# A change to a kernel

A Trainium2 kernel in raw Bass. Each change is traced through the code before it is run; then its result is given, and at the end why.

## The inputs

From the reference program:

~~~python
kernel_name = 'mk_vit_tower_d2_tok_img768_r4_566277'
~~~

The reference program's inputs, by name, type and shape:

~~~text
x: float32 [32, 3, 96, 96]
L0_tok_W: float32 [192, 768]
L0_tok_b: float32 [192]
L0_attn_W_q: float32 [192, 192]
L0_attn_W_k: float32 [192, 192]
L0_attn_W_v: float32 [192, 192]
L0_ffn_input_ids: int32 [1, 512]
L0_ffn_gate_w: float32 [192, 8]
L0_ffn_gate_bias: float32 [8]
L0_ffn_w1: float32 [8, 192, 768]
L0_ffn_w2: float32 [8, 768, 192]
L0_ffn_w3: float32 [8, 192, 768]
L0_ffn_w1s: float32 [192, 768]
L0_ffn_w2s: float32 [768, 192]
L0_ffn_w3s: float32 [192, 768]
L1_attn_Wq: float32 [192, 192]
L1_attn_Wk: float32 [192, 192]
L1_attn_Wv: float32 [192, 192]
L1_attn_Wu: float32 [192, 192]
L1_attn_Wg: float32 [36, 192]
L1_attn_Wo: float32 [192, 192]
L1_attn_prior_mu: float32 [1, 1, 12, 16]
L1_attn_prior_log_tau: float32 [1, 1, 12, 1]
L1_ffn_shared_gate: float32 [192, 384]
L1_ffn_shared_up: float32 [192, 384]
L1_ffn_shared_down: float32 [384, 192]
L1_ffn_routed_gate: float32 [3, 192, 384]
L1_ffn_routed_up: float32 [3, 192, 384]
L1_ffn_routed_down: float32 [3, 384, 192]
L1_ffn_router_w: float32 [192, 3]
L1_ffn_routing_bias: float32 [3]
~~~

## The kernel

This version passes the check below. Parts that the changes do not touch are left out, as marked.

~~~python
from contextlib import ExitStack
import concourse.bass as bass
from concourse import mybir
F32 = mybir.dt.float32
F32R = mybir.dt.float32r
I32 = mybir.dt.int32
ALU = mybir.AluOpType
ACT = mybir.ActivationFunctionType
AX = mybir.AxisListType
IMAGES, CHANNELS, SIDE, PATCH = 32, 3, 96, 16
SEQ = (SIDE // PATCH) ** 2
TOK = IMAGES * SEQ
D = 192
P = 128
TILES = TOK // P
CH = 3
CHW = TOK // CH
# ... lines 18 to 23 left out
HALF = D // 2
# ... lines 25 to 29 left out
E0, F0 = 8, 768
# ... lines 31 to 33 left out
WT = 256
WORKS = (PICKS * TOK - E0) // WT + E0
SLOTS = WORKS * WT
FULL = -(-TOK // WT)
LIMIT = 10.0
SILU_LIMIT = 9.999546021312976
NWA = 3 * D + E0 + E1P
EPS = 1e-5
LN_TILES = (((0, 4), (4, 7), (7, 9)),) + (((0, 3), (3, 6), (6, 9)),) * 3
LN_BANKS = (((5, 6), (7, 0), (1, 4)), ((4, 5), (4, 5), (7, 4)), ((0, 1), (6, 7), (0, 1)), ((3, 4), (0, 1), (7, 4)))
# ... lines 44 to 49 stand in the diff
C_TRI = C_MASK + GW
C_COS = C_TRI + GW
C_SIN = C_COS + HD
C_T = C_SIN + HD
C_RT = C_T + 1
C_NRT = C_RT + 1
C_LOW = C_NRT + 1
C_BEFORE = C_LOW + E0 * E0
# ... lines 58 to 80 left out
class Moe:
    def __init__(self, experts, width):
        self.works = experts + 1
        self.width = width
        self.fc = width // P
        self.cols = 4 * width + self.fc * D
# ... lines 87 to 99 left out
def tower(nc, patches, tokw, consts, rows, wa, l1w, wo, moe0w, moe0d, moe1w, xs, ys, out):
    with ExitStack() as ctx:
# ... lines 102 to 105 left out
        bank = [ctx.enter_context(nc.psum_tensor(f"bank{i}", [P, 512], F32)) for i in range(8)]
        H = sb("H", [P, TILES, D])
# ... lines 108 to 153 left out
        W0 = []
        with r1a:
            for b in range(2):
                W0.append(dict(
                    stage=sb(f"stage{b}", [P, 4 * F0], F32, r1a),
                    h=sb(f"w0h{b}", [P, 2, F0], F32R, r1a), l=sb(f"w0l{b}", [P, 2, F0], F32R, r1a),
                    t=sb(f"w0t{b}", [P, 2, F0], F32R, r1a), down=sb(f"w0d{b}", [P, MOE0.fc, D], F32, r1a)))
            with ExitStack() as s:
                zero = sb("zero", [P, ZW], F32, s)
            XR = [sb(f"XR{b}", [P, WT // P, 256], F32, r1a) for b in range(2)]
            XWh = [sb(f"XWh{b}", [P, 2 * WT], F32R, r1a) for b in range(2)]
            XWl = [sb(f"XWl{b}", [P, 2 * WT], F32R, r1a) for b in range(2)]
            YO = [sb(f"YO{b}", [P, WT // P, D], F32, r1a) for b in range(2)]
# ... lines 167 to 179 left out
            with ExitStack() as s:
                A0 = dict(s=[sb(f"a0s{b}", [P, CHW], F32, s) for b in range(2)],
# ... lines 182 to 233 left out
        x_T, x_hi, x_lo, y_done = (sem(s) for s in ("x_T", "x_hi", "x_lo", "y_done"))
# ... lines 235 to 258 left out
        PBLK = [(2 * j, min(2 * j + 2, TILES)) for j in range(5)]
        @block.sync
        def _(sp):
# ... lines 262 to 268 left out
            sp.dma_start(W0[0]["stage"][:, 0:2 * NWA], wa).then_inc(ld_stage[0], 16)
            sp.dma_start(W0[1]["stage"][:, 0:2 * QKVG], l1w).then_inc(ld_stage[1], 16)
# ... lines 271 to 273 left out
            sp.dma_start(W0[0]["stage"][:], moe0w[0]).then_inc(ld_stage[0], 16)
            sp.dma_start(W0[0]["down"].rearrange("p a b -> p (a b)"), moe0d[0]).then_inc(ld_w2[0], 16)
# ... lines 276 to 281 left out
            experts = {}
# ... lines 283 to 288 left out
            def load_down(n):
                if n >= 2:
                    sp.wait_ge(S["down_ready"], 9 + 2 * (n - 2))
                sp.dma_start(W0[n % 2]["down"].rearrange("p a b -> p (a b)"), moe0d[bass.ds(
                    experts[n], 1)].rearrange("e p c -> (e p) c")).then_inc(ld_w2[n % 2], 16)
# ... lines 294 to 317 left out
            for c in range(CH):
                sp.wait_ge(moe_sems[1]["acc_done"], last + 3 * (c + 1))
                sp.dma_start(out.rearrange("(t p) d -> p t d", p=P)[:, 3 * c:3 * c + 3, :],
                             H[:, 3 * c:3 * c + 3, :]).then_inc(stored, 16)
            sp.wait_ge(stored, 16 * CH)
        def moe_pe(pe, m, W, A, S, n, odd, first, after=None):
            FC = m.fc
            def gate_up(c):
                if c == 0:
                    pe.wait_ge(S["w_lo"], n * m.pieces + m.pieces)
                for fc in range(FC):
                    par = ((3 * odd + c) * FC + fc) % 2
                    if not (first and c == 0 and fc < 2):
                        pe.wait_ge(S["h_ready"], n * (3 * FC) + (c * FC + fc - 1))
# ... lines 332 to 337 left out
                    last.then_inc(S["gu_ready"], 1)
            def down(nn, o, c):
                q = (o * 3 + c) % 2
                pe.wait_ge(S["hl_ready"], nn * (3 * FC) + (c + 1) * FC)
                for t in range(3):
                    d = 9 * nn + 3 * c + t
                    if d >= 4:
                        pe.wait_ge(S["acc_done"], d - 3)
# ... lines 346 to 354 left out
                    last.then_inc(S["down_ready"], 1)
# ... lines 356 to 385 left out
        def moe_weights_act(act, m, W, S, L, n, odd, i, used, n_pairs):
            if i == 0:
                act.wait_ge(L[odd], n_pairs)
                if used is not None:
                    act.wait_ge(S["down_ready"], used)
            src, hi = split_hi_piece(m, W, odd, i)
            nc.scalar.activation(hi, src, ACT.Copy).then_inc(S["w_hi"], 1)
        def moe_weights_pool(pool, m, W, S, n, odd, pieces=None):
            for i in range(m.pieces) if pieces is None else pieces:
# ... lines 395 to 397 left out
                src, hi, dst = split_lo_piece(m, W, odd, i)
                nc.gpsimd.tensor_tensor(dst, src, hi.bitcast(F32), ALU.subtract).then_inc(S["w_lo"], 1)
        def moe_act(act, m, W, A, S, L, n, odd, first, last, n_pairs, after=None):
            FC = m.fc
            for c in range(CH):
                for fc in range(FC):
                    par = ((3 * odd + c) * FC + fc) % 2
                    k1 = c * FC + fc + 1
                    act.wait_ge(S["gu_ready"], n * (3 * FC) + k1)
                    if not (first and k1 <= 2):
                        act.wait_ge(S["h_ready"], n * (3 * FC) + (k1 - 2))
                    nc.scalar.activation(A["s"][par][:], bank[par][:, 0:CHW], ACT.Silu).then_inc(S["silu_ready"], 1)
# ... lines 410 to 417 left out
        def moe_high(act, m, A, S, n, odd, k):
# ... lines 419 to 421 left out
            act.wait_ge(S["h_ready"], n * (3 * FC) + (k + 1))
# ... lines 423 to 430 left out
        def moe_acc(dve, m, S, n, c, weight):
            for t in range(3):
                tile = 3 * c + t
                dve.wait_ge(S["down_ready"], n * 9 + (tile + 1))
                if weight is None:
                    nc.vector.tensor_tensor(H[:, tile, :], bank[4 + (9 * n + tile) % 4][:, 0:D], H[:, tile, :],
                                            ALU.add).then_inc(S["acc_done"], 1)
                else:
                    dve.wait_ge(S["acc_done"], n * 9 + (tile - 8))
                    nc.vector.scalar_tensor_tensor(
                        out=H[:, tile, :], in0=bank[4 + (9 * n + tile) % 4][:, 0:D], scalar=weight(tile),
                        in1=H[:, tile, :], op0=ALU.mult, op1=ALU.add).then_inc(S["acc_done"], 1)
        def moe_dve(dve, m, A, S, n, odd, first, weight, before, after=None):
            FC = m.fc
            for c in range(CH):
                for fc in range(FC):
                    par = ((3 * odd + c) * FC + fc) % 2
                    k1 = c * FC + fc + 1
                    dve.wait_ge(S["gu_ready"], n * (3 * FC) + k1)
                    dve.wait_ge(S["silu_ready"], n * (3 * FC) + k1)
                    if not (first and k1 <= 2):
                        dve.wait_ge(S["hl_ready"], n * (3 * FC) + (k1 - 2))
                    nc.vector.tensor_tensor(A["hf"][par][:], bank[2 + par][:, 0:CHW], A["s"][par][:],
                                            ALU.mult).then_inc(S["h_ready"], 1)
# ... lines 455 to 460 left out
                elif c > 0:
                    moe_acc(dve, m, S, n, c - 1, weight)
        FC0 = MOE0.fc
        S0, S1 = moe_sems
        def e_operands(n, c, w, cols):
            ws = [w["h"][cols], w["l"][cols], w["h"][cols], w["t"][cols], w["t"][cols]]
            if c is not None:
                xc = slice(c * CHW, (c + 1) * CHW)
                xpart = [X01h[:, xc], X01h[:, xc], X01l[:, xc], X2h[:, xc], X2l[:, xc]]
            else:
                h, l = XWh[n], XWl[n]
                xpart = [h[:, 0:WT], h[:, 0:WT], l[:, 0:WT], h[:, WT:2 * WT], l[:, WT:2 * WT]]
# ... lines 473 to 475 left out
        def e_silu(fc, width, routed):
            return bank[gate_bank(fc, True)][:, 0:width] if routed else A0["s"][fc % 2][:, 0:width]
        def e_gate_up(pe, q, n, par, c, units=range(MOE0.fc)):
            width = WT if c is None else CHW
            if units[0] == 0:
                if c is None:
                    pe.wait_ge(x_lo, n)
                pe.wait_ge(S0["w_lo"], n * 4 + 4)
            for fc in units:
                if c is not None or (isinstance(n, int) and n == 1 and fc < 2):
                    if not (isinstance(q, int) and q == 0 and fc < 2):
                        pe.wait_ge(S0["silu_ready"], q * FC0 + (fc - 1))
                elif not (isinstance(n, int) and n == 1 and fc == 2):
                    pe.wait_ge(S0["h_ready"], q * FC0 + (fc - 2))
                if not (isinstance(q, int) and q == 0 and fc < 2):
                    pe.wait_ge(S0["clip_ready"], q * FC0 + (fc - 1))
                for mat in range(2):
                    for i, (x, w) in enumerate(e_operands(par, c, W0[par], (slice(0, P), mat,
                                                                            slice(fc * P, fc * P + P)))):
                        b = 2 + fc % 2 if mat else gate_bank(fc, c is None)
                        last = nc.tensor.matmul(bank[b][:, 0:width], w, x, start=(i == 0), stop=(i == 4))
                last.then_inc(S0["gu_ready"], 1)
        def e_down(pe, q, qpar, n, par, shared, loaded):
            pe.wait_ge(S0["h_ready"], q * FC0 + FC0)
# ... lines 500 to 522 stand in the diff
                    last = nc.tensor.transpose(bank[6][:, half * WT + t * P:half * WT + (t + 1) * P],
                                               XR[par][:, t, half * P:(half + 1) * P], ident)
            last.then_inc(x_T, 1)
        def e_split_act(act, n, par, i, staged, q):
            if i == 0:
                act.wait_ge(ld_stage[par], staged)
                if q is not None:
                    act.wait_ge(S0["gu_ready"], q * FC0)
            mat, two = i // 2, i % 2
            nc.scalar.activation(W0[par]["t" if two else "h"][:, mat, :],
                                 W0[par]["stage"][:, (2 * mat + two) * F0:(2 * mat + two + 1) * F0],
                                 ACT.Copy).then_inc(S0["w_hi"], 1)
        def e_split_low(engine, eng, n, par):
            for i in range(4):
                eng.wait_ge(S0["w_hi"], n * 4 + (i + 1))
                if i or not isinstance(n, int) or n:
                    eng.wait_ge(S0["w_lo"], n * 4 + i)
                mat, two = i // 2, i % 2
                src = W0[par]["stage"][:, (2 * mat + two) * F0:(2 * mat + two + 1) * F0]
                if two:
                    dst = W0[par]["t"][64:P, mat, :]
                    ins = engine.tensor_tensor(dst, src[64:P], dst.bitcast(F32), ALU.subtract)
                else:
                    ins = engine.tensor_tensor(W0[par]["l"][:, mat, :], src, W0[par]["h"][:, mat, :].bitcast(F32),
                                               ALU.subtract)
                ins.then_inc(S0["w_lo"], 1)
        def e_act(act, q, width, following, rows, store, between={}):
            routed = width == WT
            for fc in range(FC0):
                act.wait_ge(S0["gu_ready"], q * FC0 + (fc + 1))
                if not routed and not (isinstance(q, int) and q == 0 and fc < 2):
                    act.wait_ge(S0["h_ready"], q * FC0 + (fc - 1))
                nc.scalar.activation(e_silu(fc, width, routed), bank[gate_bank(fc, routed)][:, 0:width],
                                     ACT.Silu).then_inc(S0["silu_ready"], 1)
                if following is not None and 1 <= fc <= 4:
                    e_split_act(act, *following[:2], fc - 1, *following[2:])
                if store is not None and fc == 5:
                    e_store(act, *store)
                if fc in between:
                    between[fc]()
            if rows is not None:
                n, par, used = rows
                act.wait_ge(x_T, n)
                if used is not None:
                    act.wait_ge(S0["gu_ready"], used)
                nc.scalar.activation(XWh[par][:], bank[6][:], ACT.Copy).then_inc(x_hi, 1)
        def e_store(act, n, par):
# ... lines 570 to 587 stand in the diff
                n, par = rows
                dve.wait_ge(x_hi, n)
                nc.vector.tensor_tensor(XWl[par][:], bank[6][:], XWh[par][:].bitcast(F32),
# ... lines 591 to 607 stand in the diff
                if (k, c) == (0, 0):
                    pe.wait_ge(ld_const, 16)
                pe.wait_ge(ln_y, 3 * k + c + 1)
                t0, t1 = LN_TILES[k][c]
                for half in range(2):
                    for t in range(t0, t1):
                        last = nc.tensor.transpose(bank[LN_BANKS[k][c][half]][:, (t - t0) * P:(t - t0 + 1) * P],
                                                   Y[:, t, half * P:(half + 1) * P], ident)
                last.then_inc(ln_xt, 1)
            def embed(j, tiles):
                t0, t1 = PBLK[j]
                if tiles[0] == t0:
                    pe.wait_ge(ld_patch[j], 16)
                n = (t1 - t0) * P
                pb = patch[:, t0 * P * PATCH_K:t1 * P * PATCH_K].rearrange("p (k n) -> p k n", n=n)
                for t in tiles:
                    for k in range(PATCH_K):
                        last = nc.tensor.matmul(bank[j][:, (t - t0) * D:(t - t0 + 1) * D],
                                                pb[:, k, (t - t0) * P:(t - t0 + 1) * P], tokw_sb[:, k, :],
                                                start=(k == 0), stop=(k == PATCH_K - 1))
                if tiles[-1] == t1 - 1:
# ... lines 629 to 634 left out
            def project_qk(b, j):
                g0, g1 = BATCHES[b]
                n = (g1 - g0) * GW
                for i in range(4):
                    a, dst = i * HALF, ring(j + i)
                    for k, (x, w) in enumerate(terms(wa3, wcols2(a, a + HALF), slice(g0 * GW, g1 * GW))):
                        last = nc.tensor.matmul(dst[0:HALF, 0:n], w, x, start=(k == 0), stop=(k == 4))
                    last.then_inc(proj_done, 1)
            def project_v(b, j):
                for i, a in enumerate(range(*BATCHES[b], 2)):
                    dst = ring(j + i)
                    for g in range(a, min(a + 2, GROUPS)):
                        for k, (x, w) in enumerate(terms(wa3, wcols2(2 * D, 3 * D), slice(g * GW, (g + 1) * GW))):
                            last = nc.tensor.matmul(dst[0:GW, (g - a) * D:(g - a + 1) * D], x, w, start=(k == 0),
# ... lines 649 to 677 left out
            def back(b):
                pe.wait_ge(a0_oc, 2 * b + 2)
                for t0, t1, at in BACK[2 * b:2 * b + 2]:
                    for t in range(t0, t1):
                        for half in range(2):
                            last = nc.tensor.transpose(
                                bank[at][:, (t - t0) * D + half * HALF:(t - t0) * D + (half + 1) * HALF],
                                oT[:, half, t * P:(t + 1) * P], ident[0:HALF, 0:HALF])
                    last.then_inc(a0_back, 1)
            def router(col, width, tiles, z):
                for t in tiles:
                    for i, (x, w) in enumerate(terms(wa3, wcols2(col, col + width), slice(t * P, (t + 1) * P))):
                        last = nc.tensor.matmul(bank[6][:, t * width:(t + 1) * width], x, w, start=(i == 0),
# ... lines 691 to 726 left out
            pe.wait_ge(ln_lo, 8)
            e_gate_up(pe, 0, 0, 0, 0, range(1))
            pe.wait_ge(a0_add, 6)
            e_gate_up(pe, 0, 0, 0, 0, range(1, 2))
            router(3 * D, E0, range(0, 3), rt_z)
            transposes(1, 1)
            pe.wait_ge(ln_lo, 9)
# ... lines 734 to 755 stand in the diff
                    e_rows(pe, n + 1, 1 - par, x_loaded)
                if w2_loaded is not None:
                    e_down(pe, n + 1, 1 - par, n - 1, 1 - par, False, w2_loaded)
            e_pe(1, 1, 32, None)
            e_pe(2, 0, 64, 16)
            e_pe(3, 1, 64, 32)
            e_pe(4, 0, 96, 32)
# ... lines 763 to 767 left out
            e_down(pe, WORKS + 2, 0, WORKS, 0, False, 8 * WORKS + 16)
# ... lines 769 to 771 left out
            def chain(i):
# ... lines 773 to 787 left out
                elif kind == "et":
# ... lines 789 to 791 left out
                for g in range(g0, g1):
# ... lines 793 to 796 left out
                    elif kind == "et":
# ... lines 798 to 804 left out
            for g in range(GROUPS):
                if g == 3:
                    transposes(2, 1)
                elif g == 5:
                    pe.wait_ge(l1_out, 8)
                    transposes(2, 2)
                pe.wait_ge(ln_lo, 12 + 2 * -(-min((g + 1) * GW, TOK) // CHW) if g != 6 else 18)
# ... lines 812 to 908 left out
            for n in range(MOE1.works):
                down = moe_pe(pe, MOE1, W1, A1, S1, n, n % 2, n == 0, router1 if n == 0 else None)
            down(E1, E1 % 2, 2)
        @block.scalar
        def _(act):
# ... lines 914 to 917 left out
            def high(k, c):
                act.wait_ge(ln_xt, 3 * k + c + 1)
                t0, t1 = LN_TILES[k][c]
                for x, b in zip((X01h, X2h), LN_BANKS[k][c]):
                    nc.scalar.activation(x[:, t0 * P:t1 * P], bank[b][:, 0:(t1 - t0) * P], ACT.Copy).then_inc(ln_hi, 1)
            def split_weights(s, wh, w2, n):
                act.wait_ge(ld_stage[s], 16)
                nc.scalar.activation(wh[:], W0[s]["stage"][:, 0:n], ACT.Copy).then_inc(split_hi, 1)
                nc.scalar.activation(w2[:], W0[s]["stage"][:, n:2 * n], ACT.Copy).then_inc(split_hi, 1)
# ... lines 927 to 972 left out
            e_split_act(act, 0, 0, 0, 32, None)
# ... lines 974 to 977 left out
            for i in range(1, 3):
                e_split_act(act, 0, 0, i, 32, None)
# ... lines 980 to 984 left out
            for i in range(2):
                projected_v(2, i)
            e_split_act(act, 0, 0, 3, 32, None)
            mixed_out(1)
            turned_out(2)
            high(1, 0)
            mixed_out(2)
# ... lines 992 to 1012 stand in the diff
            e_act(act, 4, WT, (3, 1, 48, 4), (3, 1, 24), None)
            e_act(act, 5, WT, (4, 0, 64, 5), (4, 0, 30), (1, 1))
            e_act(act, 6, WT, (5, 1, 64, 6), (5, 1, 36), (2, 0))
            with act.Fori(0, (WORKS - 6) // 2, 1) as i:
                e_act(act, i * 2 + 7, WT, (i * 2 + 6, 0, i * 16 + 80, i * 2 + 7), (i * 2 + 6, 0, i * 12 + 42),
                      (i * 2 + 3, 1))
                e_act(act, i * 2 + 8, WT, (i * 2 + 7, 1, i * 16 + 80, i * 2 + 8), (i * 2 + 7, 1, i * 12 + 48),
                      (i * 2 + 4, 0))
            e_act(act, WORKS + 1, WT, (WORKS, 0, 8 * WORKS + 32, WORKS + 1), (WORKS, 0, FC0 * (WORKS + 1)),
                  (WORKS - 3, 1))
            e_act(act, WORKS + 2, WT, None, None, (WORKS - 2, 0))
# ... lines 1024 to 1048 left out
            def head_copies(g):
                if g >= 2:
                    act.wait_ge(l1_A, 3 * (g - 1))
                elif g == 0:
# ... lines 1053 to 1146 left out
        def _(pool):
# ... lines 1148 to 1163 left out
            pool.wait_ge(S0["w_lo"], 4)
# ... lines 1165 to 1188 left out
            def rotate(j):
# ... lines 1190 to 1194 left out
                for i in range(2):
                    a, b = i * hh, (1 - i) * hh
                    table = const[0:GW, C_SIN + a:C_SIN + a + hh].unsqueeze(1).unsqueeze(1)
                    nc.gpsimd.tensor_tensor(B4[:, :, :, a:a + hh], src[:, :, :, b:b + hh],
                                            table.to_broadcast([GW, n, 2 * HEADS, hh]), ALU.mult).then_inc(l1_rb, 1)
# ... lines 1200 to 1253 left out
        def _(dve):
            own = Steps(dve, dve_step)
            def statistics(k, c):
                t0, t1 = LN_TILES[k][c]
                for t in range(t0, t1):
                    own.step(nc.vector.bn_stats(stat[:, t, :], H[:, t, :]))
                own.settle()
                for t in range(t0, t1):
                    own.step(nc.vector.bn_aggr(mv[:, t, :], stat[:, t, :]))
                own.settle()
                nc.vector.tensor_scalar(ve[:, t0:t1], mv[:, t0:t1, 1], EPS, None, ALU.add).then_inc(ln_var, 1)
            def normal(k, c):
                t0, t1 = LN_TILES[k][c]
                dve.wait_ge(ln_sd, 3 * k + c + 1)
                own.link(nc.vector.reciprocal(rstd[:, t0:t1], sd[:, t0:t1]))
                for t in range(t0, t1):
                    own.step(nc.vector.tensor_scalar(Y[:, t, 0:D], H[:, t, :], mv[:, t, 0:1], rstd[:, t:t + 1],
                                                     ALU.subtract, ALU.mult))
                own.settle()
                nc.vector.tensor_copy(Y[:, t0:t1, D:256], Y[:, t0:t1, P:D]).then_inc(ln_y, 1)
            def low(k, c):
                t0, t1 = LN_TILES[k][c]
                for i, (xl, xh) in enumerate(((X01l, X01h), (X2l, X2h))):
                    dve.wait_ge(ln_hi, 6 * k + 2 * c + i + 1)
                    nc.vector.tensor_tensor(xl[:, t0 * P:t1 * P], bank[LN_BANKS[k][c][i]][:, 0:(t1 - t0) * P],
                                            xh[:, t0 * P:t1 * P].bitcast(F32), ALU.subtract).then_inc(ln_lo, 1)
            def compare(keys, E):
                shape = [P, TILES, E, E]
                r = keys.rearrange("p (t e) -> p t e", e=E)
                other, mine = r.unsqueeze(2).to_broadcast(shape), r.unsqueeze(3).to_broadcast(shape)
                k0 = rk[0][:, 0:TILES * E * E].rearrange("p (t e j) -> p t e j", e=E, j=E)
                k1 = rk[1][:, 0:TILES * E * E].rearrange("p (t e j) -> p t e j", e=E, j=E)
                low = const[:, C_LOW:C_LOW + E0 * E0].rearrange("p (e j) -> p e j", j=E0)[:, 0:E, 0:E]
                own.step(nc.vector.tensor_tensor(k0, other, mine, ALU.is_gt))
                own.link(nc.vector.tensor_tensor(k1, other, mine, ALU.is_equal))
                own.link(nc.vector.tensor_tensor(k1, k1, low.unsqueeze(1).to_broadcast(shape), ALU.mult))
                own.link(nc.vector.tensor_tensor(k0, k0, k1, ALU.add))
                own.link(nc.vector.tensor_reduce(rt[5][:, 0:TILES * E].rearrange("p (t e) -> p t e", e=E), k0, AX.X,
                                                 ALU.add))
            def share(sc, E, comb_out, clip):
                rnk = rt[5][:, 0:TILES * E]
                own.link(nc.vector.scalar_tensor_tensor(out=rnk, in0=rnk, scalar=1.5, in1=sc, op0=ALU.is_lt,
                                                        op1=ALU.mult))
# ... lines 1297 to 1300 left out
                own.link(nc.vector.tensor_tensor(comb_out, rnk.rearrange("p (t e) -> p t e", e=E),
                                                 rsum[1][:].unsqueeze(2).to_broadcast([P, TILES, E]), ALU.mult))
            def pair(b, t0, t1):
                return bank[b][:, 0:(t1 - t0) * D].rearrange("p (t d) -> p t d", d=D)
            dve.wait_ge(ld_row, 16)
            bias = row[:, R_TOKB:R_TOKB + D].unsqueeze(1)
            def embedded(j):
                t0, t1 = PBLK[j]
                dve.wait_ge(tok_done, j + 1)
                own.step(nc.vector.tensor_tensor(H[:, t0:t1, :], pair(j, t0, t1), bias.to_broadcast([P, t1 - t0, D]),
# ... lines 1311 to 1322 left out
            def divide(b):
# ... lines 1324 to 1329 left out
                nc.vector.tensor_tensor(pm, pm, rr[:, g0:g1].unsqueeze(2).to_broadcast([GW, n, GW]),
                                        ALU.mult).then_inc(a0_p, 1)
            def attended(b):
                for i in range(2 * b, 2 * b + 2):
                    t0, t1, at = BACK[i]
                    dve.wait_ge(a0_back, i + 1)
                    nc.vector.tensor_tensor(H[:, t0:t1, :], pair(at, t0, t1), H[:, t0:t1, :],
# ... lines 1337 to 1344 left out
            low(0, 0)
# ... lines 1346 to 1353 left out
            low(0, 1)
            low(0, 2)
# ... lines 1356 to 1365 left out
            low(1, 0)
# ... lines 1367 to 1369 left out
            normal(1, 1)
            statistics(1, 2)
            normal(1, 2)
            low(1, 1)
            z, e, u, l, sc = (rt[i][:] for i in range(5))
            def scores():
                dve.wait_ge(rt_z, 1)
# ... lines 1377 to 1382 stand in the diff
                own.step(nc.vector.scalar_tensor_tensor(out=e, in0=u, scalar=1.0, in1=e, op0=ALU.subtract,
                                                        op1=ALU.subtract))
                own.link(nc.vector.reciprocal(sc, u))
                own.link(nc.vector.tensor_tensor(e, e, sc, ALU.mult))
                dve.wait_ge(rt_ln, 1)
# ... lines 1388 to 1393 stand in the diff
                    row[:, R_GB:R_GB + E0].unsqueeze(1).to_broadcast([P, TILES, E0]), ALU.add))
            def choose():
                nc.vector.tensor_scalar(sel[:], rt[5][:], 1.5, None, ALU.is_lt).then_inc(r_own, 1)
                dve.wait_ge(r_own, 1)
                own.link(nc.vector.tensor_scalar(selsum[:, 0:E0], sel[:, 0:E0], 0.0, None, ALU.mult))
                for t in range(TILES):
                    ins = nc.vector.tensor_tensor(selsum[:, (t + 1) * E0:(t + 2) * E0], selsum[:, t * E0:(t + 1) * E0],
                                                  sel[:, t * E0:(t + 1) * E0], ALU.add)
                    if t < TILES - 1:
                        own.link(ins)
                    else:
                        ins.then_inc(r_sel, 1)
# ... lines 1406 to 1409 left out
            def bases():
                dve.wait_ge(r_pos, 1)
                own.link(nc.vector.tensor_copy(count[:], bank[7][:, TILES * E0:(TILES + 1) * E0]))
                k0 = rk[0][:, 0:E0 * FULL].rearrange("p (e k) -> p e k", k=FULL)
                own.link(nc.vector.tensor_tensor(
                    k0, count[:].unsqueeze(2).to_broadcast([P, E0, FULL]),
                    const[:, C_FULL:C_FULL + FULL].unsqueeze(1).to_broadcast([P, E0, FULL]), ALU.is_gt))
                own.link(nc.vector.tensor_reduce(works[:], k0, AX.X, ALU.add))
                k1 = rk[1][:, 0:E0 * E0].rearrange("p (e j) -> p e j", j=E0)
                own.link(nc.vector.tensor_tensor(k1, lower, works[:].unsqueeze(1).to_broadcast(ee), ALU.mult))
                own.link(nc.vector.tensor_reduce(base[:], k1, AX.X, ALU.add))
                own.link(nc.vector.tensor_scalar(count[:], base[:], float(WT), 1.0, ALU.mult, ALU.add))
            def slots():
                own.link(nc.vector.tensor_tensor(te(slot[:]), te(bank[7][:, 0:TILES * E0]),
                                                 count[:].unsqueeze(1).to_broadcast([P, TILES, E0]), ALU.add))
                own.link(nc.vector.tensor_tensor(slot[:], slot[:], sel[:], ALU.mult))
                own.step(nc.vector.tensor_reduce(smx[:], te(slot[:]), AX.X, ALU.max))
                own.link(nc.vector.tensor_reduce(smn[:], te(slot[:]), AX.X, ALU.add))
                own.link(nc.vector.tensor_tensor(smn[:], smn[:], smx[:], ALU.subtract))
                own.step(nc.vector.tensor_scalar(idx[:, 0, :], smx[:], -1.0, None, ALU.add))
                own.settle()
                nc.vector.tensor_scalar(idx[:, 1, :], smn[:], -1.0, None, ALU.add).then_inc(r_idx, 1)
            def experts():
                own.link(nc.vector.tensor_tensor(works[:], works[:], base[:], ALU.add))
                k0 = rk[0][:, 0:WORKS * E0].rearrange("p (k e) -> p k e", e=E0)
                own.link(nc.vector.tensor_tensor(
                    k0, const[:, C_WORK:C_WORK + WORKS].unsqueeze(2).to_broadcast([P, WORKS, E0]),
                    works[:].unsqueeze(1).to_broadcast([P, WORKS, E0]), ALU.is_ge))
                own.link(nc.vector.tensor_reduce(eidf[:], k0, AX.X, ALU.add))
                nc.vector.tensor_scalar(eid[:], eidf[:], 1.0, float(E0), ALU.add, ALU.min).then_inc(r_eid, 1)
            def weights():
                own.link(nc.vector.tensor_tensor(te(rt[0][:]), te(slot[:]), smx[:].unsqueeze(2).to_broadcast(
                    [P, TILES, E0]), ALU.is_equal))
                own.link(nc.vector.tensor_tensor(te(rt[0][:]), te(rt[0][:]), comb[:], ALU.mult))
# ... lines 1444 to 1460 stand in the diff
            e_dve(dve, 5, 1, WT, 11, (4, 0), lambda: e_copy(dve, 2, 0, None))
            e_dve(dve, 6, 0, WT, 13, (5, 1), lambda: e_copy(dve, 3, 1, 16))
            with dve.Fori(0, (WORKS - 6) // 2, 1) as i:
                e_dve(dve, i * 2 + 7, 1, WT, i * 4 + 15, (i * 2 + 6, 0), lambda: e_copy(dve, i * 2 + 4, 0, i * 16 + 16))
                e_dve(dve, i * 2 + 8, 0, WT, i * 4 + 17, (i * 2 + 7, 1), lambda: e_copy(dve, i * 2 + 5, 1, i * 16 + 32))
            e_dve(dve, WORKS + 1, 1, WT, 2 * WORKS + 3, (WORKS, 0), lambda: e_copy(dve, WORKS - 2, 0, 8 * WORKS - 32))
            e_dve(dve, WORKS + 2, 0, WT, 2 * WORKS + 5, None, lambda: e_copy(dve, WORKS - 1, 1, 8 * WORKS - 16))
# ... lines 1468 to 1472 left out
            own.step(nc.vector.tensor_tensor(tmu[:].rearrange("p (h d) -> p h d", d=HD),
                                             row[0:GW, R_MU:R_MU + D].rearrange("p (h d) -> p h d", d=HD),
                                             tau[:].unsqueeze(2).to_broadcast([GW, HEADS, HD]), ALU.mult))
            own.link(nc.vector.tensor_scalar(tden[:], tau[:], t_col, None, ALU.add))
            own.link(nc.vector.reciprocal(tau[:], tden[:]))
            own.link(nc.vector.tensor_scalar(tden[:], tau[:], -1.0 / float(HD) ** 0.5, None, ALU.mult))
            def mixture(c):
                dve.wait_ge(ld_g[c], 16 * PICKS * 3)
                for j in range(PICKS):
                    for t in range(3 * c, 3 * c + 3):
                        own.step(nc.vector.scalar_tensor_tensor(
                            out=H[:, t, :], in0=G[:, t, j, :], scalar=wpick[:, j, t:t + 1], in1=H[:, t, :],
                            op0=ALU.mult, op1=ALU.add))
                    own.settle()
            for c in range(CH):
# ... lines 1488 to 1490 left out
                low(2, c)
            def gw(ap):
                return ap.rearrange("p g (h d) -> p g h d", d=HD)
            def chain(i):
# ... lines 1495 to 1499 left out
                if kind == "us":
# ... lines 1501 to 1505 left out
                    own.link(nc.vector.tensor_tensor(w, w, QK[:, g0:g1, 2 * D:3 * D], ALU.mult))
                    own.link(nc.vector.tensor_reduce(UB[:, g0:g1], gw(w), AX.X, ALU.add))
                    nc.vector.tensor_tensor(ES[:, g0:g1, HEADS:2 * HEADS], UB[:, g0:g1],
                                            tden[:].unsqueeze(1).to_broadcast([GW, n, HEADS]),
                                            ALU.mult).then_inc(l1_s, 1)
                elif kind == "st":
# ... lines 1512 to 1517 left out
                elif kind == "et":
                    nc.vector.tensor_copy(ES[:, g0:g1, 0:HEADS], b[0:GW, 0:n * HEADS].rearrange(
                        "p (g h) -> p g h", h=HEADS)).then_inc(l1_read, 1)
                else:
# ... lines 1522 to 1531 left out
                    own.step(nc.vector.tensor_tensor(al, al, sh, ALU.mult))
                    own.link(nc.vector.tensor_scalar(be, be, inv_t, None, ALU.mult))
                    nc.vector.tensor_tensor(ga, cum[:, :, HEADS:2 * HEADS], be, ALU.mult).then_inc(l1_read, 1)
                    dve.wait_ge(l1_read, i + 1)
                    own.link(nc.vector.tensor_tensor(ga, ga, sh, ALU.add))
                    own.link(nc.vector.tensor_scalar(ga, ga, neg_inv_t, None, ALU.mult))
            def cosines(j):
# ... lines 1539 to 1542 left out
                nc.vector.tensor_tensor(gw(rotA[j % 2][:, 0:n, :]), gw(QK[:, g0:g1, 0:2 * D]),
                                        table.to_broadcast([GW, n, 2 * HEADS, HD]), ALU.mult).then_inc(l1_ra, 1)
# ... lines 1545 to 1549 left out
            def widen_queries(j):
# ... lines 1551 to 1559 left out
                own.step(nc.vector.tensor_tensor(CK[o][:, 0, 0:n, :], ES[:, g0:g1, 0:HEADS],
                                                 rn[o][:, 0:n, HEADS:2 * HEADS], ALU.mult))
                nc.vector.tensor_tensor(CK[o][:, 1, 0:n, :], ES[:, g0:g1, HEADS:2 * HEADS],
                                        rn[o][:, 0:n, HEADS:2 * HEADS], ALU.mult).then_inc(l1_ck, 1)
                for i in range(3):
                    own.step(nc.vector.tensor_tensor(CQ[o][:, i, 0:n, :], CO[:, i, g0:g1, :], rn[o][:, 0:n, 0:HEADS],
                                                     ALU.mult))
# ... lines 1567 to 1571 left out
                for i in range(3):
                    ins = nc.vector.tensor_tensor(
                        qw[o][:, 0:n, :, i * HD:(i + 1) * HD], gw(QK[:, g0:g1, 0:D]),
                        CQ[o][:, i, 0:n, :].unsqueeze(3).to_broadcast([GW, n, HEADS, HD]), ALU.mult)
# ... lines 1576 to 1579 left out
            def masks(g):
                if g >= 2:
                    dve.wait_ge(l1_O, g - 1)
                for k in range(3):
                    dve.wait_ge(l1_A, 3 * g + k + 1)
                    nc.vector.tensor_tensor(
                        AT[g % 2][:, 4 * k:4 * k + 4, :], bank[3 + k][0:GW, 0:4 * GW].rearrange(
                            "p (h q) -> p h q", q=GW),
                        tri.unsqueeze(1).to_broadcast([GW, 4, GW]), ALU.mult).then_inc(l1_Am, 1)
            def head_means(b):
# ... lines 1590 to 1592 left out
                nc.vector.tensor_scalar(HM[:, g0:g1], HM[:, g0:g1], 1.0 / HD, None, ALU.mult).then_inc(l1_mu, 1)
# ... lines 1594 to 1603 left out
            def add_outputs(steps):
                for i in steps:
                    kind, t, b, _ = OUTPUT[i]
                    if kind == "f":
                        dve.wait_ge(l1_f, t + 1)
                        nc.vector.tensor_tensor(H[:, t, :], bank[b][:, 0:D], H[:, t, :], ALU.add).then_inc(l1_h, 1)
# ... lines 1610 to 1677 left out
def kernel(**inputs):
# ... lines 1679 to 1684 left out
    side = SIDE // PATCH
# ... lines 1686 to 1735 left out
~~~

## The check

Each version is built for the chip and then run in the instruction-level simulator with its race detector on. The run must end, and the outputs must be finite and agree with the reference within bounds. A version can fail by a data race, a semaphore race, a deadlock, NaN or inf, wrong values, a read of memory that it has not written, or a refusal by the build. The simulator fills memory that was never written with NaN and refuses most reads of bytes that still belong to an earlier tile. The race detector takes semaphore waits and drains, with what follows from them, as order. Queue order serves between TensorE's matmuls and transposes, except in the row-tile case below; on another engine it does not order a compute instruction's write after an earlier compute instruction's read, whatever the distance. It also counts as data races, when nothing orders them, two engines on one PSUM bank and 32-partition quadrant, reads included; two matmuls from different row tiles of one tiling mode into one bank and quadrant; and two Pool instructions in which different Q7 cores both read or both write the same 16 partitions, the cores being counted from each operand's start partition. A wait on an engine's compute instruction covers its earlier compute instructions. Most reads of SBUF or PSUM bytes last written under another tensor's name are refused, padding included.

## Change 1, to the kernel above

~~~diff
--- before.py
+++ after.py
@@ -44,6 +44,8 @@
 ZW = 1536
 RING = (5, 6, 2)
 S_BANK, PT_BANK, PV_BANK = (3, 7, 0), (1, 1, 0), ((3, 4), (7, 1), (2, 6))
+SHARED_AT = ((4, 0), (4, 1), (5, 0), (5, 1), (6, 0), (6, 1), (4, 0), (4, 1), (5, 0))
+SHARED_ADD = ((0, 2, 4), (2, 4, 5), (4, 6, 6), (6, 8, 4), (8, 9, 5))
 BACK = ((0, 2, 3), (2, 3, 4), (3, 5, 7), (5, 6, 1), (6, 8, 6), (8, 9, 3))
 C_ID = 0
 C_MASK = C_ID + P
@@ -500,23 +502,27 @@
             pe.wait_ge(ld_w2[par], loaded)
             for t in range(3 if shared else 2):
                 if shared:
-                    d = 3 * q + t
-                    if d >= 2:
-                        pe.wait_ge(S0["acc_done"], d - 1)
-                elif isinstance(n, int) and n == 1:
-                    pe.wait_ge(S0["acc_done"], 8 + t)
+                    at, side = SHARED_AT[3 * q + t]
+                    dst = bank[at][:, side * D:(side + 1) * D]
+                    if q == 2 and side == 0:
+                        pe.wait_ge(S0["acc_done"], at - 3)
                 else:
-                    pe.wait_ge(y_done, n * 2 + (t - 3))
+                    dst = bank[e_bank(t)][:, 0:D]
+                    if isinstance(n, int) and n == 1:
+                        pe.wait_ge(S0["acc_done"], len(SHARED_ADD))
+                    else:
+                        pe.wait_ge(y_done, n * 2 + (t - 3))
                 for fc in range(FC0):
-                    last = nc.tensor.matmul(bank[e_bank(qpar, t, shared)][:, 0:D],
-                                            A0["h"][qpar][:, fc, t * P:(t + 1) * P], W0[par]["down"][:, fc, :],
+                    last = nc.tensor.matmul(dst, A0["h"][qpar][:, fc, t * P:(t + 1) * P], W0[par]["down"][:, fc, :],
                                             start=(fc == 0), stop=(fc == FC0 - 1))
                 last.then_inc(S0["down_ready"], 1)
-        def e_bank(qpar, t, shared):
-            return 4 + ((qpar + t) % 2 if shared else (1 + t) % 2)
+        def e_bank(t):
+            return 4 + (1 + t) % 2
         def e_rows(pe, n, par, loaded):
             pe.wait_ge(ld_x[par], loaded)
-            if not (isinstance(n, int) and n == 1):
+            if isinstance(n, int) and n == 1:
+                pe.wait_ge(S0["acc_done"], 3)
+            else:
                 pe.wait_ge(x_lo, n - 1)
             for half in range(2):
                 for t in range(WT // P):
@@ -570,18 +576,24 @@
             act.wait_ge(y_done, n * 2)
             dst = ys[bass.ds(n - 1, 1)] if not isinstance(n, int) else ys[n - 1:n]
             act.dma_start(dst.rearrange("w (a p) d -> p (w a) d", p=P), YO[par][:]).then_inc(st_y[par], 16)
+        def e_clip(dve, q, fc, width):
+            dve.wait_ge(S0["gu_ready"], q * FC0 + (fc + 1))
+            if width == CHW and not (q == 0 and fc < 2):
+                dve.wait_ge(S0["h_ready"], q * FC0 + (fc - 1))
+            nc.vector.tensor_scalar(A0["t"][fc % 2][:, 0:width], bank[2 + fc % 2][:, 0:width], LIMIT, -LIMIT,
+                                    ALU.min, ALU.max).then_inc(S0["clip_ready"], 1)
+        def e_product(dve, q, qpar, fc, width):
+            dve.wait_ge(S0["silu_ready"], q * FC0 + (fc + 1))
+            dve.wait_ge(S0["clip_ready"], q * FC0 + (fc + 1))
+            nc.vector.scalar_tensor_tensor(out=A0["h"][qpar][:, fc, 0:width], in0=e_silu(fc, width, width == WT),
+                                           scalar=SILU_LIMIT, in1=A0["t"][fc % 2][:, 0:width], op0=ALU.min,
+                                           op1=ALU.mult).then_inc(S0["h_ready"], 1)
         def e_dve(dve, q, qpar, width, freed, rows, before, between={}):
             if freed is not None:
                 dve.wait_ge(S0["down_ready"], freed)
             for fc in range(FC0):
-                dve.wait_ge(S0["gu_ready"], q * FC0 + (fc + 1))
-                nc.vector.tensor_scalar(A0["t"][fc % 2][:, 0:width], bank[2 + fc % 2][:, 0:width], LIMIT, -LIMIT,
-                                        ALU.min, ALU.max).then_inc(S0["clip_ready"], 1)
-                dve.wait_ge(S0["silu_ready"], q * FC0 + (fc + 1))
-                dve.wait_ge(S0["clip_ready"], q * FC0 + (fc + 1))
-                nc.vector.scalar_tensor_tensor(out=A0["h"][qpar][:, fc, 0:width], in0=e_silu(fc, width, width == WT),
-                                               scalar=SILU_LIMIT, in1=A0["t"][fc % 2][:, 0:width], op0=ALU.min,
-                                               op1=ALU.mult).then_inc(S0["h_ready"], 1)
+                e_clip(dve, q, fc, width)
+                e_product(dve, q, qpar, fc, width)
                 if fc in between:
                     between[fc]()
             if rows is not None:
@@ -591,17 +603,17 @@
                                         ALU.subtract).then_inc(x_lo, 1)
             if before is not None:
                 before()
-        def e_acc(dve, c):
-            for t in range(3):
-                dve.wait_ge(S0["down_ready"], 3 * c + t + 1)
-                nc.vector.tensor_tensor(H[:, 3 * c + t, :], bank[e_bank(c % 2, t, True)][:, 0:D], H[:, 3 * c + t, :],
-                                        ALU.add).then_inc(S0["acc_done"], 1)
+        def e_acc(dve, i):
+            t0, t1, at = SHARED_ADD[i]
+            dve.wait_ge(S0["down_ready"], t1)
+            nc.vector.tensor_tensor(H[:, t0:t1, :], bank[at][:, 0:(t1 - t0) * D].rearrange("p (t d) -> p t d", d=D),
+                                    H[:, t0:t1, :], ALU.add).then_inc(S0["acc_done"], 1)
         def e_copy(dve, n, par, stored_):
             if stored_ is not None:
                 dve.wait_ge(st_y[par], stored_)
             for t in range(WT // P):
                 dve.wait_ge(S0["down_ready"], n * 2 + (8 + t))
-                nc.vector.tensor_copy(YO[par][:, t, :], bank[e_bank(0, t, False)][:, 0:D]).then_inc(y_done, 1)
+                nc.vector.tensor_copy(YO[par][:, t, :], bank[e_bank(t)][:, 0:D]).then_inc(y_done, 1)
         @block.tensor
         def _(pe):
             def transposes(k, c):
@@ -734,22 +746,20 @@
             transposes(1, 2)
             pe.wait_ge(ln_lo, 10)
             router(3 * D, E0, range(3, 6), rt_z)
-            e_gate_up(pe, 0, 0, 0, 0, range(2, 3))
             pe.wait_ge(ln_lo, 12)
             router(3 * D, E0, range(6, 9), rt_z)
-            e_gate_up(pe, 0, 0, 0, 0, range(3, FC0))
-            e_gate_up(pe, 1, 0, 0, 1, range(2))
+            e_gate_up(pe, 0, 0, 0, 0, range(2, FC0))
             pe.wait_ge(r_sel, 1)
             nc.tensor.matmul(bank[7][:, 0:(TILES + 1) * E0], const[:, C_ONE:C_ONE + P], selsum[:], start=True,
                              stop=False)
             nc.tensor.matmul(bank[7][:, 0:TILES * E0], const[:, C_BEFORE:C_BEFORE + P], sel[:], start=False,
                              stop=True).then_inc(r_pos, 1)
-            e_gate_up(pe, 1, 0, 0, 1, range(2, FC0))
+            e_gate_up(pe, 1, 0, 0, 1)
             e_down(pe, 0, 0, 0, 0, True, 16)
+            e_down(pe, 1, 1, 0, 0, True, 16)
             e_gate_up(pe, 2, 0, 0, 2)
-            e_down(pe, 1, 1, 0, 0, True, 16)
+            e_rows(pe, 1, 1, 32)
             e_down(pe, 2, 0, 0, 0, True, 16)
-            e_rows(pe, 1, 1, 32)
             def e_pe(n, par, x_loaded, w2_loaded, last=False):
                 e_gate_up(pe, n + 2, n, par, None)
                 if not last:
@@ -992,21 +1002,21 @@
             deviations(1, 1)
             deviations(1, 2)
             high(1, 1)
-            def last_high():
+            def softplus():
                 high(1, 2)
-            def softplus():
                 act.wait_ge(rt_neg, 1)
                 nc.scalar.activation(rt[1][:], rt[1][:], ACT.Exp).then_inc(rt_e, 1)
                 act.wait_ge(rt_u, 1)
                 nc.scalar.activation(rt[3][:], rt[2][:], ACT.Ln).then_inc(rt_ln, 1)
                 act.wait_ge(rt_sp, 1)
                 nc.scalar.activation(rt[4][:], rt[3][:], ACT.Sqrt).then_inc(rt_sc, 1)
-            e_act(act, 0, CHW, None, None, None, {1: last_high, 2: softplus})
+            e_act(act, 0, CHW, None, None, None, {1: softplus})
             e_act(act, 1, CHW, None, None, None)
+            for i in range(4):
+                e_split_act(act, 1, 1, i, 32, None)
             e_act(act, 2, CHW, None, None, None)
-            for n in (1, 2):
-                for i in range(4):
-                    e_split_act(act, n, n % 2, i, 16 * n + 16, None if n == 1 else 2)
+            for i in range(4):
+                e_split_act(act, 2, 0, i, 48, 3)
             act.wait_ge(x_T, 1)
             nc.scalar.activation(XWh[1][:], bank[6][:], ACT.Copy).then_inc(x_hi, 1)
             e_act(act, 3, WT, None, (2, 0, None), None)
@@ -1377,6 +1387,7 @@
                 own.link(nc.vector.tensor_copy(z, bank[6][:, 0:TILES * E0]))
                 nc.vector.scalar_tensor_tensor(out=e, in0=z, scalar=-1.0, in1=z, op0=ALU.mult,
                                                op1=ALU.min).then_inc(rt_neg, 1)
+                e_clip(dve, 0, 2, CHW)
                 dve.wait_ge(rt_e, 1)
                 nc.vector.tensor_scalar(u, e, 1.0, None, ALU.add).then_inc(rt_u, 1)
                 dve.wait_ge(rt_u, 1)
@@ -1388,6 +1399,7 @@
                 own.link(nc.vector.tensor_tensor(l, l, e, ALU.subtract))
                 nc.vector.scalar_tensor_tensor(out=l, in0=z, scalar=0.0, in1=l, op0=ALU.max,
                                                op1=ALU.add).then_inc(rt_sp, 1)
+                e_clip(dve, 0, 3, CHW)
                 dve.wait_ge(rt_sc, 1)
                 own.link(nc.vector.tensor_tensor(
                     u.rearrange("p (t e) -> p t e", e=E0), sc.rearrange("p (t e) -> p t e", e=E0),
@@ -1444,17 +1456,31 @@
                 own.step(nc.vector.tensor_reduce(wpick[:, 0, :], te(rt[0][:]), AX.X, ALU.add))
                 own.link(nc.vector.tensor_tensor(te(rt[1][:]), comb[:], te(rt[0][:]), ALU.subtract))
                 own.link(nc.vector.tensor_reduce(wpick[:, 1, :], te(rt[1][:]), AX.X, ALU.add))
-            def placed():
-                bases()
-                slots()
-            e_dve(dve, 0, 0, CHW, None, None, None,
-                  {1: lambda: low(1, 2), 2: scores, 3: lambda: compare(u, E0), 4: choose})
-            e_dve(dve, 1, 1, CHW, None, None, lambda: e_acc(dve, 0), {1: placed, 2: experts})
-            e_dve(dve, 2, 0, CHW, 3, None, lambda: e_acc(dve, 1))
+            for fc in range(2):
+                e_clip(dve, 0, fc, CHW)
+                e_product(dve, 0, 0, fc, CHW)
+            low(1, 2)
+            scores()
+            compare(u, E0)
+            choose()
+            e_product(dve, 0, 0, 2, CHW)
+            e_clip(dve, 0, 4, CHW)
+            bases()
+            slots()
+            e_product(dve, 0, 0, 3, CHW)
+            e_clip(dve, 0, 5, CHW)
+            e_product(dve, 0, 0, 4, CHW)
+            experts()
+            e_product(dve, 0, 0, 5, CHW)
+            e_dve(dve, 1, 1, CHW, None, None, None)
             e_split_low(nc.vector, dve, 1, 1)
-            e_acc(dve, 2)
+            for i in range(3):
+                e_acc(dve, i)
+            e_dve(dve, 2, 0, CHW, 3, None, None)
             dve.wait_ge(x_hi, 1)
             nc.vector.tensor_tensor(XWl[1][:], bank[6][:], XWh[1][:].bitcast(F32), ALU.subtract).then_inc(x_lo, 1)
+            for i in range(3, 5):
+                e_acc(dve, i)
             e_dve(dve, 3, 1, WT, 6, (2, 0), None)
             e_dve(dve, 4, 0, WT, 9, (3, 1), lambda: e_copy(dve, 1, 1, None),
                   {1: lambda: share(sc, E0, comb[:], True), 3: weights})
~~~

### Trace

1. Diff, hunk by hunk.
 - New tables `SHARED_AT` (bank and half per shared tile) and `SHARED_ADD` (tile range and bank per add).
 - `e_down`: shared outputs go to banks 4, 5, 6 in two 192-column halves; `acc_done` waits change. `e_bank(t)` loses arguments. `e_rows(1)` waits `acc_done` 3.
 - `e_clip`/`e_product` split out, with a new `h_ready` wait for width CHW; `e_acc` adds up to two tiles at once.
 - PE order: gate_up(0) units 2..5 after `ln_lo` 12; position matmuls before gate_up(1); down(0), down(1), gate_up(2), rows(1), down(2).
 - ACT: `softplus` takes in high(1,2) at fc 1; work 1 weights split before e_act(2); work 2 split gets q=3.
 - DVE: q=0 unrolled, clips inside `scores`; adds regrouped.

2. Shared tiles. 3q+t = 0..8 gives (4,0),(4,1),(5,0),(5,1),(6,0),(6,1),(4,0),(4,1),(5,0). The adds read tiles 0-1 from bank 4, 2-3 from 5, 4-5 from 6, 6-7 from 4, 8 from 5. They agree, and `down_ready` waits t1 = 2, 4, 6, 8, 9 match the PE issue order 0..8. Columns 0:384 of 512 fit one bank.

3. Does the second group's `start` damage the first half? The Trainium skill's PSUM page says the flag clears has_written bits over the bank, not data, and harms only a group still open. Here all six matmuls of one tile finish before the next tile starts, so the first half is complete.

4. Do adds collide with the PE in a bank? Add 0 reads bank 4 after count 2; the PE then writes 5 and 6. The PE returns to bank 4 at tile 6 with at-3 = 1, and to bank 5 at tile 8 with at-3 = 2. Tile 7 has no wait, but tile 6's wait stands ahead of it on the PE and add 0 was the only bank 4 reader. Add 3 waits for 8, when the PE moves to bank 5. Routed work 1 waits `len(SHARED_ADD)` = 5. Banks 4 and 5 hold.

5. Bank 6 is new for down. Earlier readers: `own.link(nc.vector.tensor_copy(z, bank[6]...))`, which precedes `r_sel` on DVE; the PE waited `r_sel` before down(1). Rows(1) overwrites bank 6 after `acc_done` 3, which is add 2, the bank 6 add. ACT reads after `x_T`, DVE after `x_hi`, and rows(2) waits `x_lo` 1. Banks 4 and 7 from transposes(1,2) are freed by `ln_lo` 12, before the position matmuls and down(0).

6. First trips of q=0 for a cycle.
 - The PE issues units 0 and 1; ACT gives silu 1, 2 and then enters `softplus`; DVE does clip/product 0, 1, then low(1,2).
 - high(1,2) is ACT's first act in `softplus`, so low(1,2) gets `ln_hi`, `ln_lo` reaches 12, the router ends, and `scores` goes on.
 - DVE increments `rt_neg`, then clip(0,2) waits gu 3. PE unit 2 needs silu 1 and clip 1: met.
 - After `rt_sp`, clip(0,3) waits gu 4, needing silu 2, clip 2: met. Its h wait is 2: met by product 1.
 - ACT leaves `softplus` once `rt_sp` arrives; silu 3 needs h 1, silu 4 needs h 2. Nothing waits backwards.

7. Rest of q=0. PE unit 4 needs silu 3, clip 3; unit 5 needs silu 4, clip 4: both present without `choose`. `choose` gives `r_sel`; the PE issues the position matmuls after unit 5, so `bases` gets `r_pos`. Product 2 gives h 3; clip 4 waits gu 5 and h 3. ACT fc 4 waits h 3, silu 5. Product 3 gives h 4; clip 5 waits gu 6, h 4. ACT fc 5 waits h 4. Product 4, `experts`, product 5 give h 6. Clip and h counts rise in fc order, as consumers assume.

8. Is `A0["t"]` overwritten under a reader? Clip(0,4) writes t[0] after h 3 (product 2); clip(0,5) after h 4. For q=1 fc 0 the wait is 5, product(0,4). For routed width no h wait is taken, but product fc-1 waited `clip_ready` of its own clip, issued after product fc-2, so that wait covers the reader. At q=3 fc 0, product(2,5)'s wait on clip 18 covers product(2,4).

9. Removed separations: `scores(); compare(u, E0); choose()` now stand adjacent. The Trainium skill's VectorE page warns that the drain does not make same-engine read-after-write safe, so does compare read u too soon? The u write is `own.link(...)`. Its body is left out, but its argument is emitted before the call, and `normal` uses `own.link(reciprocal(rstd...))` followed by a step reading rstd, so link waits after its instruction. Compare's reduce into rt[5] is also a link, so `sel` reads it settled. `slots` to `experts`: works and base were settled by links; idx 1 reads smn, which experts leaves alone.

10. q=1 and q=2. PE gate_up(1) needs silu and clip 5, 6 onward. h[1] is fresh; q=2 writes h[0] after `down_ready` 3. DVE then runs split_low(1), needing w_hi 5..8; ACT gives these after e_act(1) and `ld_stage[1]` 32. That load's expert id comes from `experts`, already issued. Adds 0..2 need six downs: down(0) waits h 6, down(1) h 12, neither waits an add. Then gate_up(2) proceeds with e_act(2) and e_dve(2). No cycle.

11. Tail. ACT split of work 2 waits gu 3*6 = 18, so every read of the W0[0] gate and up weights is done, where the old argument 2 gave 12 behind e_act(2). x_hi follows x_T from rows(1). DVE waits x_hi 1 before adds 3, 4; does PE down(2) need those? No, only 1 and 2, and h 18, already done. SP's `load_down(2)` waits 9 and gets it. Rows(1) ahead of down(2) needs `ld_x[1]` 32; the loading lines are left out, and the printed lines show no dependence on down(2).

12. Loop expressions: `q == 0` sits behind `width == CHW`, and `SHARED_AT[3 * q + t]` behind `shared`, so Fori values never meet them. Remaining users of S0 `acc_done` printed are 1, 2, 3 and 5, with total 5. Left-out lines could hold another; none is shown.

13. Operands: the add takes one PSUM input, [P,2,192] against H of the same shape, output SBUF: legal. Add 4 has one tile. H tiles are disjoint between adds, and later H readers stand behind many clip waits.

14. Forecast. No fault was met. The riskiest new access is bank 6 shared by router scores, shared tiles 4-5 and row transposes; `pe.wait_ge(S0["acc_done"], 3)` and the earlier `r_sel` wait close it. Residual doubt lies in left-out Pool and SP lines. A pass is expected.

Verdict before the run: it passes the check (chance of passing: 86 in 100).

### Result

The version passed the check. It also gave the right result on a Trainium2 chip.

## Why change 1 passed

A near version failed with a data race:

~~~text
RaceCondition: Single-core race (core 0)
WRITE(a0t0) without proper synchronization with prior op READ(a0t0) which is DVE instruction #145, but this WRITE is only synchronized with DVE instructions through #143.
Prior Instruction I-5146 : DVE TensorScalarPtr wait:S[moe0_clip_ready]>=3 out=[dt.float32@a0h0_set+768:[[2304, 128], [1, 384]]] in=[dt.float32@a0s0_set:[[384, 128], [1, 384]], 9.999546021312977, dt.float32@a0t0_set:[[384, 128], [1, 384]]] op0=AluOpType.min reverse0=False op1=AluOpType.mult reverse1=False apply_transpose=False is_tensor_scalar_addr=False is_scalar_tensor_tensor=True is_tensor_tensor_scan=False negate_second_output=False  update:S[moe0_h_ready]++1
[cut]
~~~

From that version to this one:

~~~diff
--- before.py
+++ after.py
@@ -579,4 +579,6 @@
         def e_clip(dve, q, fc, width):
             dve.wait_ge(S0["gu_ready"], q * FC0 + (fc + 1))
+            if width == CHW and not (q == 0 and fc < 2):
+                dve.wait_ge(S0["h_ready"], q * FC0 + (fc - 1))
             nc.vector.tensor_scalar(A0["t"][fc % 2][:, 0:width], bank[2 + fc % 2][:, 0:width], LIMIT, -LIMIT,
                                     ALU.min, ALU.max).then_inc(S0["clip_ready"], 1)
~~~

The place that the near version breaks is `A0["t"]`, two buffers indexed by `fc % 2`. The kernel before the change ran clip and product alternately. Before clip fc rewrote a buffer, product fc-1 had waited `clip_ready` for its own clip, issued after product fc-2, the buffer's last reader. That wait covered the reader.

The change breaks the alternation for q=0: `e_product(dve, 0, 0, 2, CHW)` is followed directly by `e_clip(dve, 0, 4, CHW)`, both on `t[0]`. The `gu_ready` wait leads back through PE unit 4 only to `silu_ready` 3 and `clip_ready` 3, both reached before product 2.

The near version lacks only the conditional `dve.wait_ge(S0["h_ready"], q * FC0 + (fc - 1))`. Its message names a read of `a0t0` by an op waiting `moe0_clip_ready` 3 and writing `a0h0_set+768`. At width 384 that is fc 2, so product 2. The message as shown does not print the write, but in the printed code it is clip 4: the next write of `t[0]`, clip (1,0), stands behind product 4's wait on `clip_ready` 5, which covers product 2. With the line, clip 4 waits `h_ready` 3, product 2's own increment.

The deciding rule comes from the check: DVE queue order does not order a write after an earlier read. The near version on a chip: not run.

The trace in hindsight. The forecast was right. Step 8 decided it: "Clip(0,4) writes t[0] after h 3 (product 2)", and the near run fails on that buffer without that wait. The recounts hold: `h_ready` 3, 4 and 5 for clips (0,4), (0,5) and (1,0), and the routed case covered by clip 18. One phrase of step 7 is wrong as written: "ACT fc 4 waits h 3, silu 5" should say that ACT waits `h_ready` 3 and then gives silu 5, since ACT itself makes that increment and never waits for it; the conclusion of the step does not change. Step 9 inferred the body of `own.link` from its uses, and steps 11, 12 and 14 left Pool, SP and other unseen lines open; the pass settles those doubts for the simulator, and the chip run gave the right result. Step 14 ranked bank 6 as riskiest, although the near failure lay in `A0["t"]`.

To carry over. When alternating producer and consumer ops on VectorE are pulled apart, recheck each rewrite of a two-deep buffer: find the wait that covers its last reader in the new order, because the wait that did so may have stood in the op moved away.
